# A change to a kernel

A Trainium2 kernel in Tile for eight cores. Each change is traced through the code before it is run; then its result is given, and at the end why.

## The inputs

From the reference program:

~~~python
kernel_name = 'mk_vit_tower_d1_tok_img256_r4_7624f6'
~~~

The reference program's inputs, by name, type and shape, before any split over the cores:

~~~text
x: bfloat16 [4, 64, 64, 64]
L0_tok_conv1_w: bfloat16 [16, 64]
L0_tok_conv1_b: bfloat16 [16]
L0_tok_bn_gamma: bfloat16 [16]
L0_tok_bn_beta: bfloat16 [16]
L0_tok_bn_mean: bfloat16 [16]
L0_tok_bn_var: bfloat16 [16]
L0_tok_conv2_w: bfloat16 [9, 16]
L0_tok_conv2_b: bfloat16 [9]
L0_attn_Wq: bfloat16 [64, 64]
L0_attn_bq: bfloat16 [64]
L0_attn_Wk: bfloat16 [64, 64]
L0_attn_bk: bfloat16 [64]
L0_attn_Wv: bfloat16 [64, 64]
L0_attn_bv: bfloat16 [64]
L0_attn_Wo: bfloat16 [64, 64]
L0_attn_bo: bfloat16 [64]
L0_ffn_gate_w: bfloat16 [64, 8]
L0_ffn_gate_b: bfloat16 [8]
L0_ffn_w1: bfloat16 [8, 64, 256]
L0_ffn_b1: bfloat16 [8, 256]
L0_ffn_w2: bfloat16 [8, 256, 64]
L0_ffn_b2: bfloat16 [8, 64]
~~~

## The kernel

This version passes the check below.

~~~python
import numpy as np
import ml_dtypes
import concourse.bass as bass
import concourse.tile as tile
from concourse import mybir
from concourse.libnrt import PhysicalAddress, logical_to_physical_core_id
from concourse.replica_groups import get_dma_mask_from_physical
F32 = mybir.dt.float32
BF = mybir.dt.bfloat16
AF = mybir.ActivationFunctionType
OP = mybir.AluOpType
AX = mybir.AxisListType
ET = mybir.EngineType
G = [list(range(8))]
BIG = 1.0e30
CAP = 2560
def input_shard_spec():
    return {"x": (("core_a", "core_b"), None, None, None)}
def _route(arm, r):
    me = arm.logical
    p = logical_to_physical_core_id(me - me % 8 + r, arm.node_id_4)
    q = PhysicalAddress.from_phys(p)
    return q.pnc, q.rid, get_dma_mask_from_physical(int(arm) % 128, p)
def _mask_between(arm, src, dst):
    base = arm.logical - arm.logical % 8
    a = logical_to_physical_core_id(base + src, arm.node_id_4)
    b = logical_to_physical_core_id(base + dst, arm.node_id_4)
    return get_dma_mask_from_physical(a, b)
def _consts():
    p = np.arange(128)
    ident = np.eye(128, dtype=np.float32)
    key = (p % 32) * 4 + p // 32
    lt = (key[:, None] < key[None, :]).astype(np.float32)
    bdiag = (p[:, None] // 32 == p[None, :] // 32).astype(np.float32)
    tie = np.zeros((128, 128), np.float32)
    tie[:, 0:8] = 8 - np.arange(8)[None, :]
    tie[0:8, 8:16] = np.eye(8)
    tie[0:8, 16:24] = -BIG * (1 - np.eye(8))
    tie[0, 32] = 1.0
    return np.concatenate([ident, lt, bdiag, tie], axis=1).astype(ml_dtypes.bfloat16)
def kernel(tc, ins, outs):
    nc = tc.nc
    V, S, T, P = nc.vector, nc.scalar, nc.tensor, nc.gpsimd
    mm = T.matmul
    out = outs[0]
    cst_d = nc.inline_tensor(_consts(), name="cst_d")
    before = (np.arange(8)[None, :] < np.arange(8)[:, None]).astype(np.float32)
    bef_d = nc.inline_tensor(before.astype(ml_dtypes.bfloat16), name="bef_d")
    with (
        tc.sbuf_pool(name="sb", bufs=1) as sb,
        tc.sbuf_pool(name="wk", bufs=2) as wk,
        tc.psum_pool(name="ps", bufs=1) as ps,
    ):
        def t(shape, dt, name):
            return sb.tile(shape, dt, name=name)
        def psS():
            return ps.tile([128, 1024], F32, name="Sx", tag="S", bufs=2)
        def psH(shape=(128, 512), dt=F32):
            return ps.tile(list(shape), dt, name="Hx", tag="H", bufs=2)
        UY = [ps.tile([128, 512], F32, name=f"UY{h}") for h in range(2)]
        pid = nc.sync.partition_id()
        xin = ins["x"]
        xc = t([64, 4, 2, 512], BF, "xc")
        xcv = xin[0].rearrange("c (q g r) w -> c q g (r w)", q=4, g=2)
        xo = t([128, 18, 64], BF, "xo")
        V.memset(xo[0:32, 0:1, :], 0.0)
        V.memset(xo[96:128, 17:18, :], 0.0)
        chan = bass.ds((pid % 2) * 32, 32)
        w1row = t([16, 64], BF, "w1row")
        prow = t([1, 5, 16], BF, "prow")
        c2in = t([9, 17], BF, "c2in")
        cst = t([128, 512], BF, "cst")
        S.dma_start(out=cst[:], in_=cst_d[:, :])
        P.dma_start(out=w1row[:], in_=ins["L0_tok_conv1_w"][:, :])
        for k, nm in enumerate(("conv1_b", "bn_gamma", "bn_beta", "bn_mean", "bn_var")):
            P.dma_start(out=prow[:, k, :], in_=ins["L0_tok_" + nm][:].unsqueeze(0))
        nc.sync.dma_start(out=xc[:, :, 0, :], in_=xcv[:, :, 0, :])
        S.dma_start(out=xc[:, :, 1, :], in_=xcv[:, :, 1, :])
        for q in range(4):
            lo, hi = q * 16 - 1, q * 16 + 17
            a, b = max(lo, 0), min(hi, 64)
            nc.sync.dma_start(
                out=xo[q * 32:q * 32 + 32, a - lo:a - lo + b - a, :],
                in_=xin[0, chan, a:b, :])
        P.dma_start(out=c2in[:, 0:16], in_=ins["L0_tok_conv2_w"][:, :])
        P.dma_start(out=c2in[:, 16:17], in_=ins["L0_tok_conv2_b"][:].unsqueeze(1))
        ident = cst[:, 0:128]
        lt = cst[:, 128:256]
        bdiag = cst[:, 256:384]
        tie = cst[:, 384:392]
        def col(v):
            return v[:].unsqueeze(1)
        wqkv = t([64, 3, 64], BF, "wqkv")
        bqkv = t([64, 3, 1], BF, "bqkv")
        for k, nm in enumerate("qkv"):
            S.dma_start(out=wqkv[:, k, :], in_=ins["L0_attn_W" + nm][:, :])
            P.dma_start(out=bqkv[:, k, :], in_=col(ins["L0_attn_b" + nm]))
        wo = t([64, 64], BF, "wo")
        S.dma_start(out=wo[:], in_=ins["L0_attn_Wo"][:, :])
        bo_bc = t([128, 64], BF, "bo_bc")
        P.dma_start(out=bo_bc[:], in_=ins["L0_attn_bo"][:].unsqueeze(0).to_broadcast([128, 64]))
        gw = t([64, 8], BF, "gw")
        P.dma_start(out=gw[:], in_=ins["L0_ffn_gate_w"][:, :])
        gb_bc = t([128, 8], BF, "gb_bc")
        P.dma_start(out=gb_bc[:], in_=ins["L0_ffn_gate_b"][:].unsqueeze(0).to_broadcast([128, 8]))
        w1 = t([128, 8, 256], BF, "w1")
        for h in range(2):
            nc.sync.dma_start(out=w1[64 * h:64 * h + 64], in_=ins["L0_ffn_w1"][:, :, :].rearrange("e d f -> d e f"))
        b1r = t([8, 256], BF, "b1r")
        P.dma_start(out=b1r[:], in_=ins["L0_ffn_b1"][:, :])
        w2 = t([128, 8, 2, 64], BF, "w2")
        for c in range(2):
            S.dma_start(out=w2[:, :, c, :], in_=ins["L0_ffn_w2"][:, c * 128:c * 128 + 128, :].rearrange("e f d -> f e d"))
        b2p = t([64, 64], BF, "b2p")
        P.memset(b2p[:], 0.0)
        P.dma_start(out=b2p[0:8, :], in_=ins["L0_ffn_b2"][:, :])
        bef = t([128, 8], BF, "bef")
        nc.sync.dma_start(out=bef[:], in_=bef_d[bass.ds(pid, 1), :].to_broadcast([128, 8]))
        eps = t([128, 1], F32, "eps")
        V.memset(eps[:], 1e-5)
        one1 = t([1, 1], F32, "one1")
        V.memset(one1[:], 1.0)
        Yt = t([128, 16, 66], BF, "Yt")
        P.memset(Yt[:], 0.0)
        ones = t([128, 128], BF, "ones")
        P.memset(ones[:], 1.0)
        ptr = psH((128, 1024), BF)
        T.transpose(ptr[0:64, 0:16], w1row[:], ident[0:16, 0:16])
        w1T = t([64, 32], BF, "w1T")
        V.memset(w1T[:], 0.0)
        V.tensor_copy(w1T[:, 0:16], ptr[0:64, 0:16])
        pf = t([1, 5, 16], F32, "pf")
        V.tensor_copy(pf[:], prow[:])
        srow = t([1, 16], F32, "srow")
        half = t([1, 16], F32, "half")
        V.memset(half[:], -0.5)
        V.tensor_scalar(srow[:], pf[:, 4, :], 1e-5, None, op0=OP.add)
        P.tensor_tensor(srow[:], srow[:], half[:], op=OP.pow)
        V.tensor_mul(srow[:], srow[:], pf[:, 1, :])
        brow = t([1, 16], F32, "brow")
        V.tensor_sub(brow[:], pf[:, 0, :], pf[:, 3, :])
        V.tensor_mul(brow[:], brow[:], srow[:])
        V.tensor_add(brow[:], brow[:], pf[:, 2, :])
        exprow = t([1, 2, 4, 32], F32, "exprow")
        V.memset(exprow[:], 0.0)
        V.memset(exprow[:, 1, :, 16:17], 1.0)
        V.tensor_copy(exprow[:, 0, :, 0:16], srow[:].unsqueeze(1).to_broadcast([1, 4, 16]))
        V.tensor_copy(exprow[:, 1, :, 0:16], brow[:].unsqueeze(1).to_broadcast([1, 4, 16]))
        psb = psH()
        for k in range(2):
            mm(psb[:, k:k + 1], exprow[:, k, :, :].rearrange("a q o -> a (q o)"), one1[:], start=True, stop=True)
        sbias = t([128, 2], F32, "sbias")
        V.tensor_copy(sbias[:], psb[:, 0:2])
        c2x = t([9, 4, 32], BF, "c2x")
        V.memset(c2x[:], 0.0)
        V.tensor_copy(c2x[:, :, 0:17], c2in[:].unsqueeze(1).to_broadcast([9, 4, 17]))
        pc2 = psH()
        mm(pc2[:, 0:9], c2x[:].rearrange("k q o -> k (q o)"), ident[0:9, 0:9], start=True, stop=True)
        c2s = t([128, 9], F32, "c2s")
        V.tensor_copy(c2s[:], pc2[:, 0:9])
        stat = t([128, 9, 128], BF, "stat")
        V.tensor_tensor(stat[:], c2s[:].unsqueeze(2).to_broadcast([128, 9, 128]),
                        bdiag.unsqueeze(1).to_broadcast([128, 9, 128]), op=OP.mult)
        pconv = psS()
        for g in range(2):
            for q in range(4):
                mm(pconv[q * 32:q * 32 + 32, g * 512:g * 512 + 512], w1T[:], xc[:, q, g, :],
                   start=True, stop=True, tile_position=(0, q * 32))
            S.activation(Yt[:, g * 8:g * 8 + 8, 1:65],
                         pconv[:, g * 512:g * 512 + 512].rearrange("p (r w) -> p r w", w=64),
                         AF.Relu, bias=sbias[:, 1:2], scale=sbias[:, 0:1])
        hps = [UY[0], UY[1]]
        for g in range(4):
            for i in range(3):
                wd = psS()
                for j in range(3):
                    mm(wd[:, j * 256:j * 256 + 256], stat[:, i * 3 + j, :],
                       Yt[:, 4 * g:4 * g + 4, 2 - j:66 - j], start=True, stop=True)
                pr = wk.tile([128, 3, 4, 64], BF, name="pr")
                V.tensor_tensor(pr[:].rearrange("p j r w -> p j (r w)"),
                                xo[:, i + 4 * g:i + 4 * g + 4, :].rearrange("p r w -> p (r w)").unsqueeze(1).to_broadcast([128, 3, 256]),
                                wd[:, 0:768].rearrange("p (j f) -> p j f", j=3), op=OP.mult)
                ho = hps[g // 2][:, (g % 2) * 256:(g % 2) * 256 + 256].rearrange("p (r w) -> p r w", w=64)
                mm(ho, ident, pr[:, 1, :, :], start=(i == 0), stop=False, skip_group_check=True)
                mm(ho[:, :, 1:64], ident, pr[:, 0, :, 0:63], start=False, stop=False, skip_group_check=True)
                mm(ho[:, :, 0:63], ident, pr[:, 2, :, 1:64], start=False, stop=(i == 2), skip_group_check=True)
        h0b = t([128, 16, 64], F32, "h0b")
        xx = t([128, 2, 1024], BF, "xx")
        xk = xx[:, 0, :].rearrange("p (t w) -> p t w", w=64)
        xT = xx[:, 1, :].rearrange("p (u k) -> p u k", k=128)
        V.memset(xk[:, :, 63:64], 1.0)
        def norm_stats(srcs, n, nm, on_act):
            st = wk.tile([128, n, 6], F32, name="st" + nm)
            for k in range(n):
                V.bn_stats(st[:, k, :], srcs(k))
            mean = wk.tile([128, n], F32, name="mean" + nm)
            var = wk.tile([128, n], F32, name="var" + nm)
            d = wk.tile([128, n], F32, name="d" + nm)
            V.tensor_add(mean[:], st[:, :, 1], st[:, :, 4])
            V.tensor_sub(d[:], st[:, :, 1], st[:, :, 4])
            V.tensor_add(var[:], st[:, :, 2], st[:, :, 5])
            V.tensor_mul(d[:], d[:], d[:])
            V.tensor_scalar(d[:], d[:], 0.25, 1e-5, op0=OP.mult, op1=OP.add)
            V.scalar_tensor_tensor(var[:], var[:], 1.0 / 64.0, d[:], op0=OP.mult, op1=OP.add)
            rstd = wk.tile([128, n], F32, name="rstd" + nm)
            P.tensor_tensor(rstd[:], var[:], nhalf[:, 0:n], op=OP.pow)
            nmr = wk.tile([128, n], F32, name="nmr" + nm)
            V.scalar_tensor_tensor(nmr[:], mean[:], -0.5, rstd[:], op0=OP.mult, op1=OP.mult)
            return rstd, nmr
        nhalf = t([128, 16], F32, "nhalf")
        V.memset(nhalf[:], -0.5)
        hv = [hps[k][:].rearrange("p (t w) -> p t w", w=64) for k in range(2)]
        rstd, nmr = norm_stats(lambda k: hps[k // 8][:, (k % 8) * 64:(k % 8) * 64 + 64], 16, "a", True)
        for k in range(16):
            V.tensor_scalar(xk[:, k, 0:63], hv[k // 8][:, k % 8, 0:63], rstd[:, k:k + 1], nmr[:, k:k + 1],
                            op0=OP.mult, op1=OP.add)
        for k in range(2):
            V.tensor_tensor(h0b[:, 8 * k:8 * k + 8, :], hv[k], bo_bc[:].unsqueeze(1).to_broadcast([128, 8, 64]), op=OP.add)
        ptx = psH((128, 1024), BF)
        for u in range(8):
            T.transpose(ptx[:, u * 128:u * 128 + 128], xx[:, 0, u * 128:u * 128 + 128], ident)
        V.tensor_copy(xx[:, 1, :], ptx[:])
        xx2 = t([128, 2, 1024], BF, "xx2")
        with tc.collective(replica_groups=G, shared_outs=[xx2[:]], sems=1, stream="x") as cc:
            for arm in tc.SwitchCoreId([ET.Pool]):
                pnc, rid, msk = _route(arm, arm.logical % 8 ^ 1)
                cc.remote_dma(xx2[:], xx[:], remote_sem=cc.sems[0], pid=pnc, routing_id=rid, dma_engine_mask=msk)
            cc.wait_inc(cc.sems[0], bin(msk).count("1"), acquire=[xx2[:]])
        xkt = [xx[:, 0, :].rearrange("p (t w) -> p t w", w=64), xx2[:, 0, :].rearrange("p (t w) -> p t w", w=64)]
        xTt = [xx[:, 1, :].rearrange("p (u k) -> p u k", k=128), xx2[:, 1, :].rearrange("p (u k) -> p u k", k=128)]
        wf = t([64, 3, 64], F32, "wf")
        wl = t([64, 3], F32, "wl")
        V.tensor_copy(wl[:], wqkv[:, :, 63])
        for k in range(3):
            V.tensor_scalar(wf[:, k, :], wqkv[:, k, :], wl[:, k:k + 1], None, op0=OP.subtract)
        V.tensor_copy(wf[:, 0, 63:64], bqkv[:, 0, :])
        V.tensor_copy(wf[:, 2, 63:64], bqkv[:, 2, :])
        wkm = t([64, 64], F32, "wkm")
        V.tensor_copy(wkm[:], wf[:, 1, :])
        V.tensor_copy(wkm[:, 63:64], bqkv[:, 1, :])
        V.memset(wf[:, 1, 63:64], 0.0)
        wqd = t([64, 2, 64], F32, "wqd")
        V.tensor_copy(wqd[:], wf[:, 0, :].unsqueeze(1).to_broadcast([64, 2, 64]))
        wkd = t([64, 2, 64], F32, "wkd")
        V.tensor_copy(wkd[:], wf[:, 1, :].unsqueeze(1).to_broadcast([64, 2, 64]))
        wvd = t([64, 2, 64], F32, "wvd")
        V.tensor_copy(wvd[:], wf[:, 2, :].unsqueeze(1).to_broadcast([64, 2, 64]))
        wkmd = t([64, 2, 64], F32, "wkmd")
        V.tensor_copy(wkmd[:], wkm[:].unsqueeze(1).to_broadcast([64, 2, 64]))
        e0 = t([64, 1], F32, "e0")
        V.tensor_copy(e0[:], cst[0:64, 416:417])
        pwo = psH((128, 1024), BF)
        T.transpose(pwo[0:64, 0:64], wo[:], ident[0:64, 0:64])
        woT = t([64, 64], F32, "woT")
        V.tensor_copy(woT[:], pwo[0:64, 0:64])
        pw = psH()
        fl = lambda a: a[:].rearrange("d a w -> d (a w)")
        mm(pw[:, 0:128], fl(wqd), fl(wkd), start=True, stop=True)
        mm(pw[:, 128:192], fl(wvd), woT[:], start=True, stop=True)
        mm(pw[:, 192:193], fl(wqd), e0[:], start=True, stop=True)
        mm(pw[:, 193:194], fl(wkmd), e0[:], start=True, stop=True)
        aT = t([128, 128], BF, "aT")
        V.tensor_scalar(aT[:], pw[:, 0:128], 0.125, None, op0=OP.mult)
        wov = t([128, 64], BF, "wov")
        V.tensor_copy(wov[:], pw[:, 128:192])
        mq = t([128, 2], BF, "mq")
        V.tensor_copy(mq[:], pw[:, 192:194])
        gwd = t([64, 8], BF, "gwd")
        V.tensor_copy(gwd[:], gw[:])
        mst = t([128, 8, 256], BF, "mst")
        P.memset(mst[:], 0.0)
        dn = t([8, 16], F32, "dn")
        V.tensor_copy(dn[:], cst[0:8, 392:408])
        b1m = t([8, 8, 256], BF, "b1m")
        for e in range(8):
            P.tensor_scalar(b1m[:, e, :], b1r[:], dn[:, e:e + 1], dn[:, 8 + e:9 + e], op0=OP.mult, op1=OP.add)
        for h in range(2):
            P.tensor_copy(mst[64 * h:64 * h + 8], b1m[:])
        qT = t([128, 16, 128], BF, "qT")
        qTv = qT[:].rearrange("p (u h) k -> p h u k", h=2)
        for n in range(2):
            for h in range(2):
                pq = psH()
                mm(pq[:], aT[64 * h:64 * h + 64, :], xT[64 * h:64 * h + 64, 4 * n:4 * n + 4, :], start=True, stop=True)
                V.tensor_copy(qTv[:, h, 4 * n:4 * n + 4, :], pq[:].rearrange("p (u k) -> p u k", k=128))
        pm = [psH(), psH()]
        for k in range(16):
            h = k % 2
            mm(pm[h][:, (k // 2) * 2:(k // 2) * 2 + 2], xT[64 * h:64 * h + 64, k // 2, :], mq[64 * h:64 * h + 64, :], start=True, stop=True)
        msk2 = t([128, 16, 2], F32, "msk2")
        for h in range(2):
            V.tensor_scalar(msk2[:].rearrange("p (u h) c -> p h u c", h=2)[:, h],
                            pm[h][:, 0:16].rearrange("p (u c) -> p u c", c=2), 0.0, None, op0=OP.not_equal)
        rmask = t([128, 16], F32, "rmask")
        V.tensor_mul(rmask[:], msk2[:, :, 0], msk2[:, :, 1])
        h1 = t([128, 16, 64], F32, "h1")
        ysc = t([128, 16, 64], F32, "ysc")
        oneh = t([128, 16, 8], BF, "oneh")
        prb = t([128, 16], F32, "prb")
        ohp = [t([128, 4, 2, 64], BF, f"ohp{k}") for k in range(2)]
        for o in ohp:
            P.memset(o[:], 0.0)
        def attention(b):
            tiles = slice(4 * b, 4 * b + 4)
            steps = []
            for s in range(2):
                for u in range(0, 8, 2):
                    for h in range(2):
                        steps.append((s, h, (u, u + 1)))
            for n, (s, h, us) in enumerate(steps):
                st = psS()
                for k, u in enumerate(us):
                    mm(st[:, k * 512:k * 512 + 512], xTt[s][64 * h:64 * h + 64, u, :],
                       qT[64 * h:64 * h + 64, tiles, :], start=True, stop=True)
                pt = wk.tile([128, 1024], BF, name="pt", bufs=4)
                S.activation(pt[:], st[:], AF.Exp)
                for k, u in enumerate(us):
                    for q in range(4):
                        for r in range(2):
                            mm(UY[r][:, q * 64:q * 64 + 64],
                               pt[64 * r:64 * r + 64, k * 512 + q * 128:k * 512 + q * 128 + 128],
                               xkt[s][64 * r:64 * r + 64, 2 * u + h, :],
                               start=(n == 0 and k == 0 and q == 0), stop=(n == 15 and k == 1), skip_group_check=True)
        def ffn(b):
            tl = slice(4 * b, 4 * b + 4)
            u = wk.tile([128, 4, 64], F32, name="u")
            V.tensor_copy(u[:].rearrange("p t w -> p (t w)"), UY[0][:, 0:256])
            V.tensor_tensor(u[:].rearrange("p t w -> p (t w)"), u[:].rearrange("p t w -> p (t w)"), UY[1][:, 0:256], op=OP.add)
            rz = wk.tile([128, 4], F32, name="rz")
            V.reciprocal(rz[:], u[:, :, 63])
            V.tensor_mul(rz[:], rz[:], rmask[:, tl])
            un = wk.tile([128, 4, 64], BF, name="un")
            V.tensor_tensor(un[:], u[:], rz[:].unsqueeze(2).to_broadcast([128, 4, 64]), op=OP.mult)
            pt = psH((128, 1024), BF)
            for k in range(2):
                T.transpose(pt[:, k * 128:k * 128 + 128], un[:, 2 * k:2 * k + 2, :].rearrange("p t w -> p (t w)"), ident)
            unT = wk.tile([128, 2, 128], BF, name="unT")
            V.tensor_copy(unT[:].rearrange("p a k -> p (a k)"), pt[:, 0:256])
            pa = [psH(), psH()]
            for k in range(4):
                h = k % 2
                mm(pa[h][:, (k // 2) * 64:(k // 2) * 64 + 64], unT[64 * h:64 * h + 64, k // 2, :], wov[64 * h:64 * h + 64, :], start=True, stop=True)
            for h in range(2):
                sel = lambda a: a[:, 4 * b:4 * b + 4, :].rearrange("p (u h) w -> p h u w", h=2)[:, h]
                V.tensor_tensor(sel(h1), pa[h][:, 0:128].rearrange("p (u w) -> p u w", w=64), sel(h0b), op=OP.add)
            rstd, nmr = norm_stats(lambda k: h1[:, 4 * b + k, :], 4, "b", False)
            x2 = wk.tile([128, 4, 2, 64], BF, name="x2")
            for k in range(4):
                V.tensor_scalar(x2[:, k], h1[:, 4 * b + k, :].unsqueeze(1).to_broadcast([128, 2, 64]),
                                rstd[:, k:k + 1], nmr[:, k:k + 1], op0=OP.mult, op1=OP.add)
            pt = psH((128, 1024), BF)
            for k in range(4):
                T.transpose(pt[:, k * 128:k * 128 + 128], x2[:, k].rearrange("p a w -> p (a w)"), ident)
            x2T = wk.tile([128, 512], BF, name="x2T")
            V.tensor_copy(x2T[:], pt[:, 0:512])
            pg = psH()
            for k in range(4):
                mm(pg[:, k * 8:k * 8 + 8], x2T[0:64, k * 128:k * 128 + 128], gwd[:], start=True, stop=True)
            lg = wk.tile([128, 4, 8], F32, name="lg")
            V.tensor_tensor(lg[:], pg[:, 0:32].rearrange("p (t e) -> p t e", e=8), gb_bc[:].unsqueeze(1).to_broadcast([128, 4, 8]), op=OP.add)
            mx = wk.tile([128, 4], F32, name="mx")
            V.tensor_reduce(mx[:], lg[:], axis=AX.X, op=OP.max)
            lm = wk.tile([128, 4, 8], F32, name="lm")
            V.tensor_tensor(lm[:], lg[:], mx[:].unsqueeze(2).to_broadcast([128, 4, 8]), op=OP.subtract)
            ex = wk.tile([128, 4, 8], F32, name="ex")
            S.activation(ex[:], lm[:], AF.Exp)
            eq = wk.tile([128, 4, 8], F32, name="eq")
            V.scalar_tensor_tensor(eq[:], lm[:], 0.0, tie.unsqueeze(1).to_broadcast([128, 4, 8]), op0=OP.is_equal, op1=OP.mult)
            V.tensor_reduce(mx[:], eq[:], axis=AX.X, op=OP.max)
            V.tensor_tensor(oneh[:, tl, :], eq[:], mx[:].unsqueeze(2).to_broadcast([128, 4, 8]), op=OP.is_equal)
            op_ = ohp[b % 2]
            V.tensor_copy(op_[:, :, :, 0:8], oneh[:, tl, :].unsqueeze(2).to_broadcast([128, 4, 2, 8]))
            sm = wk.tile([128, 4], F32, name="sm")
            V.tensor_reduce(sm[:], ex[:], axis=AX.X, op=OP.add)
            V.reciprocal(prb[:, tl], sm[:])
            pt = psH((128, 1024), BF)
            for k in range(4):
                T.transpose(pt[:, k * 128:k * 128 + 128], op_[:, k].rearrange("p a w -> p (a w)"), ident)
            ohT = wk.tile([128, 512], BF, name="ohT")
            V.tensor_copy(ohT[:], pt[:, 0:512])
            hm = wk.tile([128, 16, 512], BF, name="hm")
            for j in range(16):
                e, c, h = j // 2, j % 2, j % 2
                hs = slice(64 * h, 64 * h + 64)
                ph = psH()
                mm(ph[:], w1[hs, e, c * 128:c * 128 + 128], x2T[hs, :], start=True, stop=False)
                mm(ph[:], mst[hs, e, c * 128:c * 128 + 128], ohT[hs, :], start=False, stop=True)
                V.tensor_scalar(hm[:, j, :], ph[:], 0.0, None, op0=OP.max)
            py = [psH(), psH()]
            for q in range(4):
                for j in range(16):
                    for r in range(2):
                        mm(py[r][:, q * 64:q * 64 + 64], hm[64 * r:64 * r + 64, j, q * 128:q * 128 + 128],
                           w2[64 * r:64 * r + 64, j // 2, j % 2, :], start=(j == 0), stop=(j == 15 and r == 1), skip_group_check=True)
                mm(py[0][:, q * 64:q * 64 + 64], ohT[0:64, q * 128:q * 128 + 128], b2p[:], start=False, stop=True, skip_group_check=True)
            y = wk.tile([128, 4, 64], F32, name="y")
            V.tensor_copy(y[:].rearrange("p t w -> p (t w)"), py[0][:, 0:256])
            V.tensor_tensor(y[:].rearrange("p t w -> p (t w)"), y[:].rearrange("p t w -> p (t w)"), py[1][:, 0:256], op=OP.add)
            V.tensor_tensor(ysc[:, tl, :], y[:], prb[:, tl].unsqueeze(2).to_broadcast([128, 4, 64]), op=OP.mult)
        for b in range(4):
            attention(b)
            ffn(b)
        cum = t([128, 16, 8], F32, "cum")
        V.tensor_copy(cum[:, 0, :], oneh[:, 0, :])
        for k in range(1, 16):
            V.tensor_tensor(cum[:, k, :], cum[:, k - 1, :], oneh[:, k, :], op=OP.add)
        cnt = t([128, 8], BF, "cnt")
        V.tensor_copy(cnt[:], cum[:, 15, :])
        allc = t([128, 8, 8], BF, "allc")
        with tc.collective(replica_groups=G, shared_outs=[allc[:]], sems=1, stream="y") as cc:
            inc = cc.remote_dma_broadcast_einops(allc[:], cnt[:], remote_sem=cc.sems[0], repeat="R p f -> S p R f")
            cc.wait_inc(cc.sems[0], inc, acquire=[allc[:]])
        offs = t([128, 8, 8], BF, "offs")
        V.tensor_tensor(offs[:], allc[:], bef[:].unsqueeze(2).to_broadcast([128, 8, 8]), op=OP.mult)
        pp = psH()
        mm(pp[:, 0:8], lt, cnt[:], start=True, stop=False)
        for r in range(8):
            mm(pp[:, 0:8], ones[:], offs[:, r, :], start=False, stop=(r == 7))
        tot = t([128, 16, 8], F32, "tot")
        V.tensor_tensor(tot[:], cum[:], pp[:, 0:8].unsqueeze(1).to_broadcast([128, 16, 8]), op=OP.add)
        kp = t([128, 16, 8], F32, "kp")
        V.scalar_tensor_tensor(kp[:], tot[:], float(CAP), oneh[:], op0=OP.is_le, op1=OP.mult)
        gate = t([128, 16], F32, "gate")
        V.tensor_reduce(gate[:], kp[:], axis=AX.X, op=OP.add)
        ob = t([128, 16, 64], BF, "ob")
        for k in range(16):
            V.scalar_tensor_tensor(ob[:, k, :], ysc[:, k, :], gate[:, k:k + 1], h1[:, k, :], op0=OP.mult, op1=OP.add)
        every = t([128, 8, 1024], BF, "every")
        obf = ob[:].rearrange("p t w -> p (t w)")
        with tc.collective(replica_groups=G, shared_outs=[every[:]], sems=1, stream="z") as cc:
            for arm in tc.SwitchCoreId([ET.Pool]):
                r = arm.logical % 8
                if r:
                    pnc, rid, msk = _route(arm, 0)
                    cc.remote_dma(every[:, r, :], obf, remote_sem=cc.sems[0], pid=pnc, routing_id=rid, dma_engine_mask=msk)
                else:
                    cc.wait_entry_barrier(synchronizes=[every[:]])
                    P.tensor_copy(every[:, 0, :], obf)
                    cc.wait_inc(cc.sems[0], sum(bin(_mask_between(arm, k, 0)).count("1") for k in range(1, 8)), acquire=[every[:]])
        ov = out.rearrange("b (h c q r) w -> b h q c (r w)", h=2, c=32, q=4)
        ev = every[:].rearrange("p (b h) f -> p b h f", h=2)
        with tc.If(nc.partition_id() == 0):
            for b in range(4):
                for h in range(2):
                    for q in range(4):
                        eng = nc.sync if q % 2 else nc.scalar
                        eng.dma_start(out=ov[b, h, q], in_=ev[q * 32:q * 32 + 32, b, h, :])
~~~

## The check

Each version is built for the chip and then run in the instruction-level simulator with its race detector on. The run must end, and the outputs must be finite and agree with the reference within bounds. A version can fail by a data race, a semaphore race, a deadlock, NaN or inf, wrong values, a read of memory that it has not written, or a refusal by the build. The simulator fills memory that was never written with NaN and refuses most reads of bytes that still belong to an earlier tile. Tile gives a tile its slot at its first write; tiles of one tag take their slots in the order in which the code first writes them, while other ready work may be reordered; a deadlock over slots is found when the kernel is built. The race detector takes semaphore waits and drains, with what follows from them, as order. Queue order serves between TensorE's matmuls and transposes, except in the row-tile case below; on another engine it does not order a compute instruction's write after an earlier compute instruction's read, whatever the distance. It also counts as data races, when nothing orders them, two engines on one PSUM bank and 32-partition quadrant, reads included; two matmuls from different row tiles of one tiling mode into one bank and quadrant; and two Pool instructions in which different Q7 cores both read or both write the same 16 partitions, the cores being counted from each operand's start partition. A wait on an engine's compute instruction covers its earlier compute instructions. Most reads of SBUF or PSUM bytes last written under another tensor's name are refused, padding included.

## Change 1, to the kernel above

~~~diff
--- before.py
+++ after.py
@@ -57,7 +57,7 @@
             return ps.tile([128, 1024], F32, name="Sx", tag="S", bufs=2)
         def psH(shape=(128, 512), dt=F32):
             return ps.tile(list(shape), dt, name="Hx", tag="H", bufs=2)
-        UY = [ps.tile([128, 512], F32, name=f"UY{h}") for h in range(2)]
+        UY = ps.tile([128, 1024], F32, name="UY")
         pid = nc.sync.partition_id()
         xin = ins["x"]
         xc = t([64, 4, 2, 512], BF, "xc")
@@ -169,7 +169,7 @@
             S.activation(Yt[:, g * 8:g * 8 + 8, 1:65],
                          pconv[:, g * 512:g * 512 + 512].rearrange("p (r w) -> p r w", w=64),
                          AF.Relu, bias=sbias[:, 1:2], scale=sbias[:, 0:1])
-        hps = [UY[0], UY[1]]
+        hps = [UY[:, 0:512], UY[:, 512:1024]]
         for g in range(4):
             for i in range(3):
                 wd = psS()
@@ -209,7 +209,7 @@
             return rstd, nmr
         nhalf = t([128, 16], F32, "nhalf")
         V.memset(nhalf[:], -0.5)
-        hv = [hps[k][:].rearrange("p (t w) -> p t w", w=64) for k in range(2)]
+        hv = [hps[k].rearrange("p (t w) -> p t w", w=64) for k in range(2)]
         rstd, nmr = norm_stats(lambda k: hps[k // 8][:, (k % 8) * 64:(k % 8) * 64 + 64], 16, "a", True)
         for k in range(16):
             V.tensor_scalar(xk[:, k, 0:63], hv[k // 8][:, k % 8, 0:63], rstd[:, k:k + 1], nmr[:, k:k + 1],
@@ -261,8 +261,10 @@
         mm(pw[:, 193:194], fl(wkmd), e0[:], start=True, stop=True)
         aT = t([128, 128], BF, "aT")
         V.tensor_scalar(aT[:], pw[:, 0:128], 0.125, None, op0=OP.mult)
-        wov = t([128, 64], BF, "wov")
-        V.tensor_copy(wov[:], pw[:, 128:192])
+        wov = t([128, 65], BF, "wov")
+        V.tensor_copy(wov[:, 0:64], pw[:, 128:192])
+        V.tensor_copy(wov[0:64, 64:65], cst[0:64, 63:64])
+        V.tensor_copy(wov[64:128, 64:65], cst[64:128, 127:128])
         mq = t([128, 2], BF, "mq")
         V.tensor_copy(mq[:], pw[:, 192:194])
         gwd = t([64, 8], BF, "gwd")
@@ -296,110 +298,279 @@
         h1 = t([128, 16, 64], F32, "h1")
         ysc = t([128, 16, 64], F32, "ysc")
         oneh = t([128, 16, 8], BF, "oneh")
-        prb = t([128, 16], F32, "prb")
-        ohp = [t([128, 4, 2, 64], BF, f"ohp{k}") for k in range(2)]
-        for o in ohp:
-            P.memset(o[:], 0.0)
-        def attention(b):
-            tiles = slice(4 * b, 4 * b + 4)
-            steps = []
+        lm = t([128, 16, 8], F32, "lm")
+        ohp = t([128, 16, 2, 64], BF, "ohp")
+        P.memset(ohp[:], 0.0)
+        blocks = [(0, 2), (2, 4), (6, 4), (10, 4), (14, 2)]
+        steps = []
+        for b, (t0, nt) in enumerate(blocks):
+            kt = 8 // nt
+            grp = []
             for s in range(2):
-                for u in range(0, 8, 2):
-                    for h in range(2):
-                        steps.append((s, h, (u, u + 1)))
-            for n, (s, h, us) in enumerate(steps):
-                st = psS()
-                for k, u in enumerate(us):
-                    mm(st[:, k * 512:k * 512 + 512], xTt[s][64 * h:64 * h + 64, u, :],
-                       qT[64 * h:64 * h + 64, tiles, :], start=True, stop=True)
-                pt = wk.tile([128, 1024], BF, name="pt", bufs=4)
-                S.activation(pt[:], st[:], AF.Exp)
-                for k, u in enumerate(us):
-                    for q in range(4):
-                        for r in range(2):
-                            mm(UY[r][:, q * 64:q * 64 + 64],
-                               pt[64 * r:64 * r + 64, k * 512 + q * 128:k * 512 + q * 128 + 128],
-                               xkt[s][64 * r:64 * r + 64, 2 * u + h, :],
-                               start=(n == 0 and k == 0 and q == 0), stop=(n == 15 and k == 1), skip_group_check=True)
-        def ffn(b):
-            tl = slice(4 * b, 4 * b + 4)
-            u = wk.tile([128, 4, 64], F32, name="u")
-            V.tensor_copy(u[:].rearrange("p t w -> p (t w)"), UY[0][:, 0:256])
-            V.tensor_tensor(u[:].rearrange("p t w -> p (t w)"), u[:].rearrange("p t w -> p (t w)"), UY[1][:, 0:256], op=OP.add)
+                for u in range(0, 8, 2 if b == 0 else kt):
+                    if b == 0:
+                        grp.append([(s, h, u + k) for h in range(2) for k in range(2)])
+                    else:
+                        for h in range(2):
+                            grp.append([(s, h, u + k) for k in range(kt)])
+            for n, keys in enumerate(grp):
+                steps.append((b, n, len(grp), keys))
+        NS = len(steps)
+        sts, pts = {}, {}
+        UYv = UY[:].rearrange("p (r c) -> p r c", r=2)
+        def qk_ops(g):
+            b, n, N, keys = steps[g]
+            t0, nt = blocks[b]
+            w = nt * 128
+            st = psS()
+            sts[g] = st
+            def one(k):
+                s, h, u = keys[k]
+                mm(st[:, k * w:k * w + w], xTt[s][64 * h:64 * h + 64, u, :],
+                   qT[64 * h:64 * h + 64, t0:t0 + nt, :], start=True, stop=True)
+            order = range(len(keys))
+            if b == 0:
+                order = [0, 2, 1, 3]
+            return [lambda k=k: one(k) for k in order]
+        def emit_exp(g):
+            pt = wk.tile([128, 1024], BF, name="pt", bufs=5)
+            S.activation(pt[:], sts.pop(g)[:], AF.Exp)
+            pts[g] = pt
+        def emit_pv(g):
+            b, n, N, keys = steps[g]
+            t0, nt = blocks[b]
+            pt = pts.pop(g)
+            for k, (s, h, u) in enumerate(keys):
+                for q in range(nt):
+                    for r in range(2):
+                        c = (k * nt + q) * 128
+                        mm(UYv[:, r, q * 64:q * 64 + 64], pt[64 * r:64 * r + 64, c:c + 128],
+                           xkt[s][64 * r:64 * r + 64, 2 * u + h, :],
+                           start=(n == 0 and k == 0 and q == 0), stop=(n == N - 1 and k == len(keys) - 1),
+                           skip_group_check=True)
+        x2Ts, ohTs, hms = {}, {}, {}
+        def chain(b, fast):
+            t0, nt = blocks[b]
+            tl = slice(t0, t0 + nt)
+            hn = nt // 2
+            E = V if fast else P
+            uc = wk.tile([128, 2, nt * 64], BF, name="uc", tag="uc")
+            V.tensor_copy(uc[:], UYv[:, :, 0:nt * 64])
+            yield
+            pt = psH()
+            for k in range(hn):
+                for r in range(2):
+                    mm(pt[:, k * 128:k * 128 + 128], uc[:, r, k * 128:k * 128 + 128], ident, start=(r == 0), stop=(r == 1))
+            unT = wk.tile([128, hn, 128], BF, name="unT", tag="unT")
+            V.tensor_copy(unT[:].rearrange("p a k -> p (a k)"), pt[:, 0:hn * 128])
+            yield
+            pa = [psH(), psH()]
+            for k in range(nt):
+                h = k % 2
+                mm(pa[h][:, (k // 2) * 65:(k // 2) * 65 + 65], unT[64 * h:64 * h + 64, k // 2, :], wov[64 * h:64 * h + 64, :], start=True, stop=True)
             rz = wk.tile([128, 4], F32, name="rz")
-            V.reciprocal(rz[:], u[:, :, 63])
-            V.tensor_mul(rz[:], rz[:], rmask[:, tl])
-            un = wk.tile([128, 4, 64], BF, name="un")
-            V.tensor_tensor(un[:], u[:], rz[:].unsqueeze(2).to_broadcast([128, 4, 64]), op=OP.mult)
+            rzv = rz[:, 0:nt].rearrange("p (u h) -> p h u", h=2)
+            pav = [pa[h][:, 0:hn * 65].rearrange("p (u w) -> p u w", w=65) for h in range(2)]
+            for h in range(2):
+                V.reciprocal(rzv[:, h], pav[h][:, :, 64])
+            V.tensor_mul(rz[:, 0:nt], rz[:, 0:nt], rmask[:, tl])
+            st = wk.tile([128, 4, 6], F32, name="stb")
+            for k in range(nt):
+                V.scalar_tensor_tensor(h1[:, t0 + k, :], pav[k % 2][:, k // 2, 0:64], rz[:, k:k + 1], h0b[:, t0 + k, :], op0=OP.mult, op1=OP.add)
+            for k in range(nt):
+                V.bn_stats(st[:, k, :], h1[:, t0 + k, :])
+            mean = wk.tile([128, 4], F32, name="meanb")
+            var = wk.tile([128, 4], F32, name="varb")
+            d = wk.tile([128, 4], F32, name="db")
+            rstd = wk.tile([128, 4], F32, name="rstdb")
+            nn = slice(0, nt)
+            E.tensor_tensor(d[:, nn], st[:, nn, 1], st[:, nn, 4], op=OP.subtract)
+            E.tensor_tensor(var[:, nn], st[:, nn, 2], st[:, nn, 5], op=OP.add)
+            E.tensor_tensor(d[:, nn], d[:, nn], d[:, nn], op=OP.mult)
+            E.tensor_scalar(d[:, nn], d[:, nn], 0.25, 1e-5, op0=OP.mult, op1=OP.add)
+            E.tensor_scalar(var[:, nn], var[:, nn], 1.0 / 64.0, None, op0=OP.mult)
+            E.tensor_tensor(var[:, nn], var[:, nn], d[:, nn], op=OP.add)
+            P.tensor_tensor(rstd[:, nn], var[:, nn], nhalf[:, nn], op=OP.pow)
+            E.tensor_tensor(mean[:, nn], st[:, nn, 1], st[:, nn, 4], op=OP.add)
+            E.tensor_scalar(mean[:, nn], mean[:, nn], 0.5, None, op0=OP.mult)
+            x2 = wk.tile([128, 4, 2, 64], BF, name="x2")
+            for k in range(nt):
+                E.tensor_scalar(x2[:, k], h1[:, t0 + k, :].unsqueeze(1).to_broadcast([128, 2, 64]),
+                                mean[:, k:k + 1], rstd[:, k:k + 1], op0=OP.subtract, op1=OP.mult)
+            yield
+            if not fast:
+                yield
+                yield
             pt = psH((128, 1024), BF)
-            for k in range(2):
-                T.transpose(pt[:, k * 128:k * 128 + 128], un[:, 2 * k:2 * k + 2, :].rearrange("p t w -> p (t w)"), ident)
-            unT = wk.tile([128, 2, 128], BF, name="unT")
-            V.tensor_copy(unT[:].rearrange("p a k -> p (a k)"), pt[:, 0:256])
-            pa = [psH(), psH()]
-            for k in range(4):
-                h = k % 2
-                mm(pa[h][:, (k // 2) * 64:(k // 2) * 64 + 64], unT[64 * h:64 * h + 64, k // 2, :], wov[64 * h:64 * h + 64, :], start=True, stop=True)
-            for h in range(2):
-                sel = lambda a: a[:, 4 * b:4 * b + 4, :].rearrange("p (u h) w -> p h u w", h=2)[:, h]
-                V.tensor_tensor(sel(h1), pa[h][:, 0:128].rearrange("p (u w) -> p u w", w=64), sel(h0b), op=OP.add)
-            rstd, nmr = norm_stats(lambda k: h1[:, 4 * b + k, :], 4, "b", False)
-            x2 = wk.tile([128, 4, 2, 64], BF, name="x2")
-            for k in range(4):
-                V.tensor_scalar(x2[:, k], h1[:, 4 * b + k, :].unsqueeze(1).to_broadcast([128, 2, 64]),
-                                rstd[:, k:k + 1], nmr[:, k:k + 1], op0=OP.mult, op1=OP.add)
-            pt = psH((128, 1024), BF)
-            for k in range(4):
+            for k in range(nt):
                 T.transpose(pt[:, k * 128:k * 128 + 128], x2[:, k].rearrange("p a w -> p (a w)"), ident)
             x2T = wk.tile([128, 512], BF, name="x2T")
-            V.tensor_copy(x2T[:], pt[:, 0:512])
+            x2Ts[b] = x2T
+            V.tensor_copy(x2T[:, 0:nt * 128], pt[:, 0:nt * 128])
+            yield
             pg = psH()
-            for k in range(4):
+            for k in range(nt):
                 mm(pg[:, k * 8:k * 8 + 8], x2T[0:64, k * 128:k * 128 + 128], gwd[:], start=True, stop=True)
             lg = wk.tile([128, 4, 8], F32, name="lg")
-            V.tensor_tensor(lg[:], pg[:, 0:32].rearrange("p (t e) -> p t e", e=8), gb_bc[:].unsqueeze(1).to_broadcast([128, 4, 8]), op=OP.add)
+            V.tensor_tensor(lg[:, nn], pg[:, 0:nt * 8].rearrange("p (t e) -> p t e", e=8), gb_bc[:].unsqueeze(1).to_broadcast([128, nt, 8]), op=OP.add)
             mx = wk.tile([128, 4], F32, name="mx")
-            V.tensor_reduce(mx[:], lg[:], axis=AX.X, op=OP.max)
-            lm = wk.tile([128, 4, 8], F32, name="lm")
-            V.tensor_tensor(lm[:], lg[:], mx[:].unsqueeze(2).to_broadcast([128, 4, 8]), op=OP.subtract)
-            ex = wk.tile([128, 4, 8], F32, name="ex")
-            S.activation(ex[:], lm[:], AF.Exp)
+            V.tensor_reduce(mx[:, nn], lg[:, nn], axis=AX.X, op=OP.max)
+            V.tensor_tensor(lm[:, tl], lg[:, nn], mx[:, nn].unsqueeze(2).to_broadcast([128, nt, 8]), op=OP.subtract)
             eq = wk.tile([128, 4, 8], F32, name="eq")
-            V.scalar_tensor_tensor(eq[:], lm[:], 0.0, tie.unsqueeze(1).to_broadcast([128, 4, 8]), op0=OP.is_equal, op1=OP.mult)
-            V.tensor_reduce(mx[:], eq[:], axis=AX.X, op=OP.max)
-            V.tensor_tensor(oneh[:, tl, :], eq[:], mx[:].unsqueeze(2).to_broadcast([128, 4, 8]), op=OP.is_equal)
-            op_ = ohp[b % 2]
-            V.tensor_copy(op_[:, :, :, 0:8], oneh[:, tl, :].unsqueeze(2).to_broadcast([128, 4, 2, 8]))
-            sm = wk.tile([128, 4], F32, name="sm")
-            V.tensor_reduce(sm[:], ex[:], axis=AX.X, op=OP.add)
-            V.reciprocal(prb[:, tl], sm[:])
+            V.scalar_tensor_tensor(eq[:, nn], lm[:, tl], 0.0, tie.unsqueeze(1).to_broadcast([128, nt, 8]), op0=OP.is_equal, op1=OP.mult)
+            V.tensor_reduce(mx[:, nn], eq[:, nn], axis=AX.X, op=OP.max)
+            V.tensor_tensor(oneh[:, tl, :], eq[:, nn], mx[:, nn].unsqueeze(2).to_broadcast([128, nt, 8]), op=OP.is_equal)
+            V.tensor_copy(ohp[:, tl, :, 0:8], oneh[:, tl, :].unsqueeze(2).to_broadcast([128, nt, 2, 8]))
+            yield
             pt = psH((128, 1024), BF)
-            for k in range(4):
-                T.transpose(pt[:, k * 128:k * 128 + 128], op_[:, k].rearrange("p a w -> p (a w)"), ident)
+            for k in range(nt):
+                T.transpose(pt[:, k * 128:k * 128 + 128], ohp[:, t0 + k].rearrange("p a w -> p (a w)"), ident)
             ohT = wk.tile([128, 512], BF, name="ohT")
-            V.tensor_copy(ohT[:], pt[:, 0:512])
-            hm = wk.tile([128, 16, 512], BF, name="hm")
-            for j in range(16):
-                e, c, h = j // 2, j % 2, j % 2
-                hs = slice(64 * h, 64 * h + 64)
-                ph = psH()
-                mm(ph[:], w1[hs, e, c * 128:c * 128 + 128], x2T[hs, :], start=True, stop=False)
-                mm(ph[:], mst[hs, e, c * 128:c * 128 + 128], ohT[hs, :], start=False, stop=True)
-                V.tensor_scalar(hm[:, j, :], ph[:], 0.0, None, op0=OP.max)
-            py = [psH(), psH()]
-            for q in range(4):
+            ohTs[b] = ohT
+            V.tensor_copy(ohT[:, 0:nt * 128], pt[:, 0:nt * 128])
+            hms[b] = wk.tile([128, 16, 512], BF, name="hm")
+            yield
+        def chunk_ops(b, j, h, ph):
+            n = blocks[b][1] * 128
+            e, c = j // 2, j % 2
+            hs = slice(64 * h, 64 * h + 64)
+            return [lambda: mm(ph, w1[hs, e, c * 128:c * 128 + 128], x2Ts[b][hs, 0:n], start=True, stop=False),
+                    lambda: mm(ph, mst[hs, e, c * 128:c * 128 + 128], ohTs[b][hs, 0:n], start=False, stop=True)]
+        def w2_ops(b, Y, first):
+            t0, nt = blocks[b]
+            hm = hms[b]
+            for q in range(nt):
+                yc = lambda r: Y[r][:, q * 64:q * 64 + 64]
                 for j in range(16):
                     for r in range(2):
-                        mm(py[r][:, q * 64:q * 64 + 64], hm[64 * r:64 * r + 64, j, q * 128:q * 128 + 128],
-                           w2[64 * r:64 * r + 64, j // 2, j % 2, :], start=(j == 0), stop=(j == 15 and r == 1), skip_group_check=True)
-                mm(py[0][:, q * 64:q * 64 + 64], ohT[0:64, q * 128:q * 128 + 128], b2p[:], start=False, stop=True, skip_group_check=True)
-            y = wk.tile([128, 4, 64], F32, name="y")
-            V.tensor_copy(y[:].rearrange("p t w -> p (t w)"), py[0][:, 0:256])
-            V.tensor_tensor(y[:].rearrange("p t w -> p (t w)"), y[:].rearrange("p t w -> p (t w)"), py[1][:, 0:256], op=OP.add)
-            V.tensor_tensor(ysc[:, tl, :], y[:], prb[:, tl].unsqueeze(2).to_broadcast([128, 4, 64]), op=OP.mult)
-        for b in range(4):
-            attention(b)
-            ffn(b)
+                        mm(yc(r), hm[64 * r:64 * r + 64, j, q * 128:q * 128 + 128], w2[64 * r:64 * r + 64, j // 2, j % 2, :],
+                           start=(j == 0 and first), stop=(j == 15 and r == 1), skip_group_check=True)
+                    if j % 8 == 7:
+                        if j == 15:
+                            mm(yc(0), ohTs[b][0:64, q * 128:q * 128 + 128], b2p[:], start=False, stop=True, skip_group_check=True)
+                        yield
+        def y_evac(b, Y):
+            t0, nt = blocks[b]
+            tl = slice(t0, t0 + nt)
+            y = wk.tile([128, 256], F32, name="y")
+            V.tensor_copy(y[:, 0:nt * 64], Y[0][:, 0:nt * 64])
+            V.tensor_tensor(ysc[:, tl, :].rearrange("p t w -> p (t w)"), y[:, 0:nt * 64], Y[1][:, 0:nt * 64], op=OP.add)
+        with tc.manual_schedule(engines={ET.PE, ET.Activation, ET.DVE, ET.Pool}):
+            chains = []
+            chunks = []
+            ready = []
+            w2gen = None
+            hold = []
+            ycols = [UYv[:, r, 256:512] for r in range(2)]
+            for f in qk_ops(0):
+                f()
+            emit_exp(0)
+            for g in range(NS):
+                b, n, N, keys = steps[g]
+                t0, nt = blocks[b]
+                qs = qk_ops(g + 1) if g + 1 < NS else []
+                hq = steps[g + 1][3][0][1] if g + 1 < NS else 0
+                cs, now = [], []
+                room = 512
+                while chunks and blocks[chunks[0][0]][1] * 128 <= room:
+                    bb, j = chunks.pop(0)
+                    room -= blocks[bb][1] * 128
+                    ph = psH()
+                    now.append((bb, j, ph))
+                    cs += chunk_ops(bb, j, 1 - hq, ph[:, 0:blocks[bb][1] * 128])
+                for k in range(max(len(qs), len(cs))):
+                    if k < len(qs):
+                        qs[k]()
+                    if k < len(cs):
+                        cs[k]()
+                if g + 1 < NS:
+                    emit_exp(g + 1)
+                for c in list(chains):
+                    try:
+                        next(c[1])
+                    except StopIteration:
+                        chains.remove(c)
+                        chunks += [(c[0], j) for j in range(16)]
+                for bb, j, ph in now:
+                    w = blocks[bb][1] * 128
+                    V.tensor_scalar(hms[bb][:, j, 0:w], ph[:, 0:w], 0.0, None, op0=OP.max)
+                    if j == 15:
+                        ready.append(bb)
+                if n == 0 and b > 0:
+                    emit_pv(g - 1)
+                    c = (b - 1, chain(b - 1, False))
+                    next(c[1])
+                    chains.append(c)
+                elif n >= 2:
+                    if n == 2:
+                        emit_pv(g - 2)
+                    emit_pv(g - 1)
+                if w2gen is None and ready and n >= 3 and blocks[ready[0]][1] * 2 <= N - 1 - n and not (ready[0] >= 3):
+                    w2b = ready.pop(0)
+                    w2gen = w2_ops(w2b, ycols, False)
+                if w2gen is not None:
+                    try:
+                        next(w2gen)
+                    except StopIteration:
+                        y_evac(w2b, ycols)
+                        w2gen = None
+            emit_pv(NS - 1)
+            assert w2gen is None, w2gen
+            last = chain(len(blocks) - 1, True)
+            next(last)
+            chains.append((len(blocks) - 1, last))
+            flip = 0
+            def pair(bb, j):
+                w = blocks[bb][1] * 128
+                ph = psS()
+                ops = [chunk_ops(bb, j + h, h, ph[:, h * 512:h * 512 + w]) for h in range(2)]
+                for k in range(2):
+                    for h in range(2):
+                        ops[h][k]()
+                o = hms[bb][:, j:j + 2, 0:w]
+                i = ph[:].rearrange("p (h c) -> p h c", h=2)[:, :, 0:w]
+                return o, i
+            def finish_w2(bb):
+                Y = [psH(), psH()]
+                for _ in w2_ops(bb, Y, True):
+                    pass
+                y_evac(bb, Y)
+            while chains or chunks or ready:
+                for c in list(chains):
+                    try:
+                        next(c[1])
+                    except StopIteration:
+                        chains.remove(c)
+                        chunks += [(c[0], j) for j in range(16)]
+                if ready:
+                    finish_w2(ready.pop(0))
+                for _ in range(2):
+                    if not chunks:
+                        break
+                    bb, j = chunks[0]
+                    del chunks[0]
+                    if j % 2 == 0:
+                        del chunks[0]
+                        o, i = pair(bb, j)
+                    else:
+                        w = blocks[bb][1] * 128
+                        ph = psS()
+                        for f in chunk_ops(bb, j, 0, ph[:, 0:w]):
+                            f()
+                        o, i = hms[bb][:, j, 0:w], ph[:, 0:w]
+                    if flip:
+                        S.activation(o, i, AF.Relu)
+                    else:
+                        V.tensor_scalar(o, i, 0.0, None, op0=OP.max)
+                    flip ^= 1
+                    if j >= 14:
+                        ready.append(bb)
+            ex = t([128, 16, 8], F32, "ex")
+            S.activation(ex[:], lm[:], AF.Exp)
+            sm = t([128, 16], F32, "sm")
+            prb = t([128, 16], F32, "prb")
+            V.tensor_reduce(sm[:], ex[:], axis=AX.X, op=OP.add)
+            V.reciprocal(prb[:], sm[:])
         cum = t([128, 16, 8], F32, "cum")
         V.tensor_copy(cum[:, 0, :], oneh[:, 0, :])
         for k in range(1, 16):
@@ -422,6 +593,7 @@
         V.scalar_tensor_tensor(kp[:], tot[:], float(CAP), oneh[:], op0=OP.is_le, op1=OP.mult)
         gate = t([128, 16], F32, "gate")
         V.tensor_reduce(gate[:], kp[:], axis=AX.X, op=OP.add)
+        V.tensor_mul(gate[:], gate[:], prb[:])
         ob = t([128, 16, 64], BF, "ob")
         for k in range(16):
             V.scalar_tensor_tensor(ob[:, k, :], ysc[:, k, :], gate[:, k:k + 1], h1[:, k, :], op0=OP.mult, op1=OP.add)
~~~

### Trace

1. The hunks in order.
- `UY` becomes one [128, 1024] F32 PSUM tile instead of two of one bank. `hps` and `hv` become slices of it.
- `wov` grows to 65 columns, with a selector from `cst`.
- Attention and FFN are rewritten. There are five `blocks`, `steps`, S-tag scores, `pt` with bufs=5, `chain` generators on H-tag tiles (bufs=2), `x2T`, `ohT` and `hm` in `wk` (bufs=2), and `w2_ops` into `UYv[:, r, 256:512]`. All of it sits under `tc.manual_schedule` for PE, Activation, DVE and Pool.
- The tail runs `pair` on S tiles, then one exp, `sm` and `prb`.
- `gate` is multiplied by `prb`.

2. PSUM space. `UY` takes 4 KiB (2 banks), S takes 2 x 4 KiB (4 banks) and H takes 2 x 2 KiB (2 banks). The total is 8 of 8 banks, so it fits. The H tag has exactly two slots.

3. Is the selector right? `cst[0:64, 63:64]` is identity column 63, so row 63 holds 1. `cst[64:128, 127:128]` has its 1 at partition 127, which is row 63 of the second half. Column 64 of `pa` is therefore the softmax sum, and `rz` scales the unnormalised product. `h1` equals the old value up to bf16 rounding of the two halves. Closed.

4. Step counts. Block 0 has nt=2, u in 0,2,4,6 and two s, which gives 8 steps. Blocks 1 to 3 have nt=4, kt=2, 16 steps each. Block 4 has kt=4 and 8 steps. NS=64.
Do two row tiles meet in one S bank in block 0? Keys 0 and 1 (h=0) fill columns 0 to 511, and keys 2 and 3 (h=1) fill 512 to 1023, so they use separate banks. `emit_pv` sends row half r to bank r. Closed.

5. `has_written`. `w2_ops(b, ycols, False)` never starts a group. The first `start` matmul of each block's PV clears the whole bank on the quadrants it touches, as the Trainium skill's PSUM page states. PV of block 2 starts at n=2 (`if n == 2: emit_pv(g - 2)`), and `w2_ops(0)` starts from n=3. The first j then overwrites and the later ones add. No later PV start falls before `y_evac`, because block 0 needs 4 <= 15 - 3 and yields four times, ending near n=7. Closed.

6. `pt` slots. At n=2, steps g-2 to g+1 are live, which is four of five. Closed.

7. When the chains and chunks run. `chain(b-1)` gets its first `next` at n=0 of block b. The generator yields after uc, unT, x2, two extra (not fast), x2T, oneh and ohT: eight yields. The calls at n=1 to 7 are numbers 2 to 8, and n=8 raises StopIteration and appends 16 chunks.
- Block 0 chunks have width 256, so `room` admits two per step: block 1 n=9..15 takes 14, and block 2 n=0 takes the last two. No chain is in the list then, since chain 1 is created afterwards.
- Block 1 chunks have width 512, one per step: j=0..6 at block 2 n=9..15, then j=7..15 at block 3 n=0..8.
- Chain 2 runs at block 3 n=1..8, so chunks of block 1 and chain 2 share those steps.

8. H slots at block 3, n=2. The iteration first does `ph = psH()` for j=9 and issues both `chunk_ops` matmuls into it. Its only reader, `V.tensor_scalar(hms[bb][:, j, 0:w], ph[:, 0:w], ...)`, stands after the chain loop. Third `next` of chain 2: `pa = [psH(), psH()]`, with k=0 writing `pa[0]` and k=1 writing `pa[1]`. Three H tiles are then wanted in two slots. `ph` holds one, `pa[0]` takes the other, and `pa[1]` needs the slot of `ph`.
Could `ph` be freed first? Its release needs the ReLU on V. Before the ReLU, V has `V.reciprocal(rzv[:, h], pav[h][:, :, 64])` for h=1, which reads `pa[1]`. PE waits on V's ReLU, and V waits on PE's k=1 matmul. In written order this is a cycle.

9. Does anything reorder V here? Normal Tile may move ready work, and the ReLU is ready once its two matmuls end. The block is under `tc.manual_schedule(engines={ET.PE, ET.Activation, ET.DVE, ET.Pool})`, which names both engines. Its body is not printed. By its name, the written order is kept on them, and the hand interleaving of `qs` and `cs` makes sense only then. Under that reading step 8 stands.

10. `ohT` slots as a second place. Tiles 0, 1, 2, 3 rotate over two slots, so `ohT` of block 3 reuses that of block 1. `w2_ops(1)` reads `ohTs[1]` through `b2p`. When does it run? Chunk j=15 of block 1 ends at block 3 n=8, and the guard `blocks[ready[0]][1] * 2 <= N - 1 - n` is 8 <= 7, false. It stays false for later n, and in block 4 (at most 7). So `w2_ops(1)` is issued only by `finish_w2` in the tail.
Chain 3 writes `ohT` of block 3 on call 8, at block 4 n=7. That V copy waits for tail matmuls. Before them on PE come the transposing matmuls of `chain(4)`, which need its `uc` copy, and that copy is behind the stuck copy on V. Written order gives a second cycle, independent of the first.

11. `hm` slots. `hm` of block 2 is first written at block 3 n=9, after `w2_ops(0)` ended in block 2. `hm` of block 3 is written in the tail after `finish_w2(1)`, since the tail tests `if ready:` before its chunks. Closed. `x2T` of block 3 is written at block 4 n=5, and its predecessor in the slot, block 1, is last read at block 3 n=8. Closed.

12. The remaining tail. Chunks of block 2 use j=0..6 at block 3 n=9..15 and j=7..14 in block 4, leaving j=15, which the odd branch handles. `pair` places h=0 and h=1 in different banks of the S tile. `assert w2gen is None` holds, because the only generator started in the loop is block 0's. Closed.

13. Operand legality. The new Pool operations touch SBUF only (`st`, `var`, `h1`, `x2`). `y_evac` takes one PSUM operand per V instruction. `scalar_tensor_tensor` on `pav` takes one PSUM tensor, with `h0b` in SBUF. `ex`, `sm` and `prb` are written before being read, and `lm` is filled for all 16 tiles by five chains. The factor `prb` moved to `gate` is algebraically the same. Closed.

14. Weighing. The arithmetic, banks and written bits hold. The H-tag demand at block 3 n=2 asks for three tiles from two slots, with the freeing read written behind a read of the third tile. The `ohT` reuse gives another cycle. Both are certain if `manual_schedule` keeps written order and vanish only if DVE or PE work may still move. A slot deadlock found when the kernel is built is forecast, with the unseen scheduler mode as the remaining doubt.

Verdict before the run: it deadlocks (chance of passing: 27 in 100).

### Result

The version deadlocked.

~~~text
concourse.bass_interp.DeadlockException: Deadlock detected!
Tile Hx_2196 (needed by I-2198, InstMatmult from kernel.py::370) is waiting for a slot of tag 'H' of pool 'ps' (bufs=2); all of that tag's slots are held by Hx_2188, Hx_2195.
If the tiles on a line above must be live at the same time, raise bufs= for their tag or give some of them another tag.
Core 0, ins I-2199, InstMatmult from kernel.py::370 deadlocked waiting for instruction I-2198, InstMatmult from kernel.py::370 to start in instruction I-2199
Core 0, ins I-2200, InstMatmult from kernel.py::370 deadlocked waiting for instruction I-2198, InstMatmult from kernel.py::370 to start in instruction I-2200
Core 0, ins I-2202, InstReciprocal from kernel.py::375 deadlocked waiting for instruction I-2199, InstMatmult from kernel.py::370 to complete in instruction I-2202
Core 0, ins I-2203, InstReciprocal from kernel.py::375 deadlocked waiting for instruction I-2198, InstMatmult from kernel.py::370 to complete in instruction I-2203
Core 0, ins I-2203, InstReciprocal from kernel.py::375 deadlocked waiting for instruction I-2202, InstReciprocal from kernel.py::375 to start in instruction I-2203
Core 0, ins I-2204, InstTensorTensor from kernel.py::376 deadlocked waiting for instruction I-2202, InstReciprocal from kernel.py::375 to complete in instruction I-2204
Core 0, ins I-2204, InstTensorTensor from kernel.py::376 deadlocked waiting for instruction I-2203, InstReciprocal from kernel.py::375 to complete in instruction I-2204
Core 0, ins I-2206, InstTensorScalarPtr from kernel.py::379 deadlocked waiting for
~~~

## Trying a fix

Step 8 found it: `Hx_2188` is `ph`, `Hx_2195` is `pa[0]`, and `Hx_2196`, wanted by I-2198, is `pa[1]`; I-2203 waits for it ahead of the ReLU. The ReLUs must precede the chain calls, and step 10's cycle needs a third `ohT` slot.

~~~diff
--- before.py
+++ after.py
@@ -426,5 +426,5 @@
             for k in range(nt):
                 T.transpose(pt[:, k * 128:k * 128 + 128], ohp[:, t0 + k].rearrange("p a w -> p (a w)"), ident)
-            ohT = wk.tile([128, 512], BF, name="ohT")
+            ohT = wk.tile([128, 512], BF, name="ohT", bufs=3)
             ohTs[b] = ohT
             V.tensor_copy(ohT[:, 0:nt * 128], pt[:, 0:nt * 128])
@@ -486,4 +486,9 @@
                 if g + 1 < NS:
                     emit_exp(g + 1)
+                for bb, j, ph in now:
+                    w = blocks[bb][1] * 128
+                    V.tensor_scalar(hms[bb][:, j, 0:w], ph[:, 0:w], 0.0, None, op0=OP.max)
+                    if j == 15:
+                        ready.append(bb)
                 for c in list(chains):
                     try:
@@ -492,9 +497,4 @@
                         chains.remove(c)
                         chunks += [(c[0], j) for j in range(16)]
-                for bb, j, ph in now:
-                    w = blocks[bb][1] * 128
-                    V.tensor_scalar(hms[bb][:, j, 0:w], ph[:, 0:w], 0.0, None, op0=OP.max)
-                    if j == 15:
-                        ready.append(bb)
                 if n == 0 and b > 0:
                     emit_pv(g - 1)
~~~

Every H tile's reads now precede the next chain's H writes, so two slots suffice. At block 4 n=7 `ohT` of blocks 1, 2 and 3 fit three slots, and the tail's `finish_w2(1)` frees one before block 4's. The third slot costs 1 KiB per partition. `hm`, `x2T` and `pt` have no later-written reader blocking a slot. The remaining risk is a race or numerical fault that the build deadlock hid, which weighs less than the closed cycles. Chance of passing: 85 in 100.

The patched version passed the check.

The patched version passed the simulator check and was not run on a chip. The patch cures the fault: it reorders V's work and gives `ohT` a third slot, keeping every part of the change. It gives up 1 KiB per partition and puts the chain's V work behind the ReLUs of its step. The pass covers both changes together; that `ohT` needed its slot rests on step 10's count, as no run tested either alone.

## Why change 1 failed

The deciding rule is the check's: a tile takes its slot at its first write, and if every slot of the tag is held it waits there until an earlier tile of the tag is released. If that release needs an instruction written behind one that waits for the new tile, a kept written order closes a cycle. The same rule decides `ohT`. Before the change each ReLU stood directly behind its two matmuls, and `ohT` was last read inside its own `ffn`.

On a chip. The build stops while the instructions are being ordered, so no program exists and nothing reaches a chip.

The trace in hindsight. The forecast was right, and steps 8 and 9 decided it. Step 9 rested on the unprinted body of `manual_schedule`; the result bears out its reading that V's written order held.

Step 10's `ohT` cycle was not reached by the failing run. Its count holds in the printed lines: `ohT` of blocks 1, 2 and 3 are all live at block 4 n=7. The patched version gives them three slots, but no run had the ReLUs moved with only two, so the cycle was not seen by itself.

Step 11 holds as well: `finish_w2(1)` precedes the first chunk of block 3 in the tail, and the pass with two `hm` slots and two `x2T` slots agrees with it.

To carry over. When generators that allocate from a pool tag are interleaved in a hand-ordered schedule, count the tag's live tiles at each first write, which may come later than the `tile()` call. Where the new tile needs a held slot, check that no remaining access of the tile that holds it stands, in an engine's kept order or through its inputs, behind an instruction that waits for the new tile.
